# A change to a kernel

A Trainium2 kernel in raw Bass. Each change is traced through the code before it is run; then its result is given, and at the end why.

## The inputs

From the reference program:

~~~python
kernel_name = 'mk_adaln_ffn_d2_seqx_r4_50f7b5'
~~~

The reference program's inputs, by name, type and shape:

~~~text
x: float32 [64, 64, 1024]
cond_512: float32 [64, 128]
L0_cond_weights: float32 [4, 64, 64, 3]
L0_cond_biases: float32 [4, 64]
L0_cond_mod_w: float32 [4, 64, 128]
L0_cond_mod_b: float32 [4, 64]
L0_ffn_identity: float32 [1024, 1024]
L1_cond_weights: float32 [4, 64, 64, 3]
L1_cond_biases: float32 [4, 64]
L1_cond_mod_w: float32 [4, 64, 128]
L1_cond_mod_b: float32 [4, 64]
L1_ffn_W_base: float32 [1024, 1024]
L1_ffn_b_base: float32 [1024]
L1_ffn_lora_A: float32 [16, 8, 1024]
L1_ffn_lora_B: float32 [16, 1024, 8]
L1_ffn_router_W: float32 [16, 1024]
L1_ffn_router_b: float32 [16]
L1_ffn_domain_prior: float32 [16]
L1_ffn_active: int32 [4]
~~~

## The kernel

This version passes the check below. Parts that the changes do not touch are left out, as marked.

~~~python
from contextlib import ExitStack
import concourse.bass as bass
import numpy as np
from concourse import mybir
ALU = mybir.AluOpType
ACT = mybir.ActivationFunctionType
F32 = mybir.dt.float32
F32R = mybir.dt.float32r
I32 = mybir.dt.int32
AX_X = mybir.AxisListType.X
NB, C, L = 64, 64, 1024
P = 128
# ... lines 13 to 15 left out
NL, K = 4, 3
# ... lines 17 to 21 left out
CHUNKS = L // P
SCALE = 1.0 / float(np.sqrt(C * K ** 2))
EPS = 1e-8
BLUR = (0.25, 0.75)
E_TOT, E_ACT, R = 16, 4, 8
ZR = E_ACT * R
NZ = ZR + E_ACT
# ... lines 29 to 33 left out
SCALES = ("s_all", "lam1", "lam1_pairs", "lam2", "lam3", "lam4", "neg4", "beta")
PREP, PREPS = 2, 20
def half(p):
    return slice(C * p, C * p + C)
def ffn_outs(ly, pairs):
    return len(BLOCKS[ly["lora"]]) * (pairs + 1)
def block_outs(ly, pairs, e):
    return len(BLOCKS[ly["lora"]]) * pairs + e + 1
def block_cols(ly, e):
# ... lines 43 to 48 stand in the diff
    with ExitStack() as ctx:
        def sb(name, shape, dt=F32):
            return ctx.enter_context(nc.sbuf_tensor(name, shape, dt))
        def sem(name):
            return ctx.enter_context(nc.semaphore(name))
        bank = [ctx.enter_context(nc.psum_tensor(f"bank{i}", [P, 512], F32)) for i in range(8)]
# ... lines 55 to 60 left out
        ident = sb("ident", [P, P])
# ... lines 62 to 65 left out
        wk = sb("wk", [P, NL, K, 2, C])
        wt = sb("wt", [P, NL, K, C])
        blur_n = sb("blur_n", [P, 6, C])
        blur_t = sb("blur_t", [P, 6, C])
# ... lines 70 to 73 left out
        m1, m2, m3, m4 = mst[:, 0:3], mst[:, 3:7], mst[:, 7:10], mst[:, 10:14]
# ... lines 75 to 82 left out
            return bass.AP(one.tensor, one.offset, [list(one.ap[0]), [one.ap[1][0] + by, 2]] + [list(d) for d in one.ap[2:]])
        x8, y8 = (w[:, 0:2 * NB * (MH + 2)].rearrange("p (e b m) -> p e b m", e=2, b=NB) for w in win)
# ... lines 85 to 97 stand in the diff
        xraw = sb("xraw", [P, 2, L + 2])
        xres = sb("xres", [P, L])
# ... lines 100 to 140 left out
        b_t = f_in[1]
        gate = sb("gate", [P, 16])
# ... lines 143 to 148 stand in the diff
            dict(x=x1, out=a["out"], w=a["L1_cond_weights"], b=a["L1_cond_biases"],
                 mw=a["L1_cond_mod_w"], mb=a["L1_cond_mod_b"], f=a["L1_ffn_W_base"], lora=True),
        ]
        names = ("w_load mw_load params f_load0 f_load1 f_load2 f_load3 modt_acc modt s_acc s_ready w2_acc w2_ready d_acc dvar_ready dsqrt "
                 "wt_acc wt_ready ends_in ends_acc "
                 "edge_ready bias_acc bias_ready fw_acc fw_hi fw_ready chain "
                 "x_load res_load d_made x_hi x_ready w2_hi w2_low v_acc v_hi v_ready u_acc z_own z_hi z_dve z_ready t_acc g_made t_hi "
# ... lines 156 to 168 stand in the diff
            def load_params(ly):
                s = ly["s"]
                for g in range(2):
                    sp.dma_start(w_in[half(g)], ly["w"].rearrange("l o i k -> o l i k")).then_inc(s["w_load"], 16)
# ... lines 173 to 247 left out
        def _(pool):
# ... lines 249 to 263 left out
            for ly in layers:
                s = ly["s"]
                def neighbours(j, ly=ly):
                    s = ly["s"]
                    pool.wait_ge(s["x_load"], 32 * j + 32)
                    for h in range(2):
                        m0, m1 = (xraw[:, h, at:at + L].rearrange("p (n e q) -> p e n q", e=2, q=2)[:, :, :, 0] for at in (0, 2))
                        nc.gpsimd.tensor_tensor(d_f[h][:, :, :], m0, m1, ALU.subtract).then_inc(s["d_made"], 1)
# ... lines 272 to 284 left out
                def edges(j):
                    put_edge(j, 0)
                    put_edge(j, 1)
                def x_next(j):
                    pool.wait_ge(s["t_ready"], 2 * j + 2)
                    pool.wait_ge(s["t_side"], 2 * j + 2)
                    neighbours(j + 1)
                    split_low(j + 1)
                def body(j, last=False):
# ... lines 294 to 300 left out
                for i, (full, hi, lo) in enumerate(((w3_st, w3_h, w3_l), (dn_st, dn_h, dn_l), (w1_st, w1_h, w1_l))):
                    pool.wait_ge(s["split_hi"], i + 1)
                    nc.gpsimd.tensor_tensor(lo[:, :], full.rearrange("p a c -> p (a c)"), hi[:, :].bitcast(F32),
                                            ALU.subtract).then_inc(s["split_ready"], 1)
# ... lines 305 to 315 stand in the diff
        @block.scalar
        def _(act):
            def prep_wt(ly, g):
                act.wait_ge(ly["s"]["wt_acc"], g + 1)
                nc.scalar.copy(wt[:, 2 * g:2 * g + 2, :, :], bank[7][:, 0:2 * K * C].rearrange("p (l k o) -> p l k o", l=2, k=K)
                               ).then_inc(ly["s"]["wt_ready"], 1)
            def prep_sqrt(ly):
                act.wait_ge(ly["s"]["dvar_ready"], 1)
                nc.scalar.activation(dsq, dvar[:, :, :], ACT.Sqrt).then_inc(ly["s"]["dsqrt"], 1)
            def prep_m13(ly):
                act.wait_ge(zs["sta_zero"], 2)
                act.wait_ge(ly["s"]["wt_ready"], 2)
# ... lines 328 to 334 stand in the diff
                    act.wait_ge(layers[0]["s"]["split_ready"], 3)
                for p in range(2):
# ... lines 337 to 348 stand in the diff
                last.then_inc(ly["s"]["mst_ready"], 1)
            def prep_prior():
                act.wait_ge(zs["ln_in"], 1)
                nc.scalar.activation(lnp[:, :], gate[0:E_TOT, 0:1], ACT.Ln).then_inc(zs["ln_ready"], 1)
# ... lines 353 to 358 left out
            def prep(i):
# ... lines 360 to 363 left out
                elif i == 4:
# ... lines 365 to 380 stand in the diff
            def w2_high(ly, j):
                for h in range(2):
                    nc.scalar.activation(w2_h[:, :, h, :], w2_st[:, :, :], ACT.Copy,
                                         scale=ly["lam2"][:, bass.ds(2 * j + h, 1)]).then_inc(ly["s"]["w2_hi"], 1)
            for n, ly in enumerate(layers):
                s = ly["s"]
                s_all, lam1, lam1_pairs, lam2, lam3, lam4, neg4, beta = (ly[k] for k in SCALES)
                if n == 0:
# ... lines 389 to 411 stand in the diff
                    nc.scalar.copy(o_h[h][:, 1:QL + 1], xraw[:, h, 2:L:4])
                    nc.scalar.copy(d_h[h][:, :, 1:QL + 1], d_f[h][:, :, :]).then_inc(s["x_hi"], 1)
                def x_next(j, h, last):
                    act.wait_ge(s["conv_acc"], 2 * j + h + 1)
                    if not last:
                        x_high(ly, j + 1, h)
                    elif not ly["lora"]:
                        x_high(layers[1], 0, h)
                def v_high(j):
                    act.wait_ge(s["v_acc"], j + 1)
                    for h in range(2):
                        nc.scalar.activation(v_h[:, :, h, :], v_ps[:, :, h, :], ACT.Copy,
                                             scale=lam3[:, bass.ds(2 * j + h, 1)]).then_inc(s["v_hi"], 1)
                def z_high(j):
                    act.wait_ge(s["u_acc"], j + 1)
                    for i in range(2):
                        nc.scalar.activation(z_f[half(i), 0, 0:4 - i, :], u_ps[half(0), i::2, :], ACT.Copy,
                                             scale=lam1_pairs[half(0), bass.ds(j, 1)]).then_inc(s["z_own"], 1)
# ... lines 430 to 446 left out
                def sum_scaled(j, h):
                    act.wait_ge(s["p_acc"], 2 * j + h + 1)
                    nc.scalar.activation(conv[h][:, 2:HL - 2:2], comp_ps[h][:, 1:QL - 1], ACT.Identity,
                                         scale=lam4[:, bass.ds(2 * j + h, 1)],
                                         bias=beta[:, bass.ds(2 * j + h, 1)]).then_inc(s["p_scaled"], 1)
                def turned_high(j, first=False):
# ... lines 453 to 462 left out
                def gate_exp(j):
                    act.wait_ge(zs["logit_ready"], j + 1)
                    nc.scalar.activation(gate[:, 8:12], gate[:, 4:8], ACT.Exp).then_inc(zs["exp_ready"], 1)
                def zt_out(j):
                    act.wait_ge(zs["zt_acc"], j + 1)
                    nc.scalar.copy(zt[0:98, :], lora_ps[0:98, 256:256 + P]).then_inc(zs["zt_ready"], 1)
                if n == 0:
# ... lines 470 to 507 stand in the diff
                    if ly["lora"]:
# ... lines 509 to 516 left out
                    x_next(j, 1, last)
# ... lines 518 to 524 stand in the diff
                    act.wait_ge(zs["bb_ready"], 1)
# ... lines 526 to 537 left out
        def _(dve):
            v = nc.vector
            stt = v.scalar_tensor_tensor
# ... lines 541 to 559 left out
            def prep_turned(ly, link):
# ... lines 561 to 564 left out
                v.tensor_copy(wsum_t[:, :, :], bank[7][0:C, :].rearrange("p (l o) -> p l o", l=NL)).then_inc(s["modt"], 1)
            def prep_styles(ly, link):
                s, s_all = ly["s"], ly["s_all"]
                dve.wait_ge(s["s_acc"], 1)
# ... lines 569 to 575 stand in the diff
                v.tensor_scalar(dvar[:, :, :], bank[6][:, 0:NL * NB].rearrange("p (l b) -> p l b", l=NL),
# ... lines 577 to 582 stand in the diff
                link(v.tensor_scalar(dtmp[:, :, :], dtmp[:, :, :], -0.5, 1.5, ALU.mult, ALU.add))
                link(v.tensor_tensor(d_all[:, :, :], dtmp[:, :, :], dsq, ALU.mult))
# ... lines 585 to 598 stand in the diff
                link(v.tensor_scalar(add3[:, :], s_all[:, 3, :], bias[:, 2:3], None, ALU.mult))
            def prep_blur_t(ly, link):
                dve.wait_ge(ly["s"]["wt_ready"], 2)
# ... lines 602 to 605 left out
                link(stt(out=blur_t[:, 1:4, :], in0=w3, scalar=BLUR[1], in1=blur_t[:, 1:4, :], op0=ALU.mult, op1=ALU.add))
                stt(out=blur_t[:, 2:5, :], in0=w3, scalar=BLUR[1], in1=blur_t[:, 2:5, :], op0=ALU.mult, op1=ALU.add
                    ).then_inc(ly["s"]["blur_ready"], 1)
            def prep_blur_n(ly, link):
                w1n = wk[:, 1, :, 0, :]
                for g in range(2):
                    last = v.tensor_scalar(blur_n[:, 3 * g:3 * g + 3, :], w1n, BLUR[0], None, ALU.mult)
                link(last)
                link(stt(out=blur_n[:, 1:4, :], in0=w1n, scalar=BLUR[1], in1=blur_n[:, 1:4, :], op0=ALU.mult, op1=ALU.add))
                stt(out=blur_n[:, 2:5, :], in0=w1n, scalar=BLUR[1], in1=blur_n[:, 2:5, :], op0=ALU.mult, op1=ALU.add
                    ).then_inc(ly["s"]["blur_ready"], 1)
            def prep_w3(ly, link):
                dve.wait_ge(ly["s"]["wt_ready"], 2)
                dve.wait_ge(zs["sta_zero"], 1)
                if ly["lora"]:
                    dve.wait_ge(layers[0]["s"]["split_ready"], 3)
                for p in range(2):
# ... lines 623 to 629 stand in the diff
                    link(stt(out=down[:, at:at + 6, :], in0=blur_t[:, :, :], scalar=tap, in1=down[:, at:at + 6, :],
                             op0=ALU.mult, op1=ALU.add))
                for p in range(2):
                    last = v.tensor_copy(dn_st[half(p), p:5, :], down[half(p), p::2, :])
                link(last)
            def prep_w2(ly):
                v.tensor_copy(w2_st[half(0), 0, :], wt[half(0), 1, 2, :])
                v.tensor_copy(w2_st[half(0), 1, :], wt[half(0), 1, 0, :])
                v.tensor_copy(w2_st[half(1), 0, :], wt[half(1), 1, 1, :]).then_inc(ly["s"]["base_ready"], 1)
            def prep_split(ly, parts):
                for full, hi in ((w3_st, w3_h), (dn_st, dn_h), (w1_st, w1_h))[parts]:
                    if hi is w1_h:
                        dve.wait_ge(ly["s"]["w1_placed"], 1)
                    v.tensor_copy(hi[:, :], full.rearrange("p a c -> p (a c)")).then_inc(ly["s"]["split_hi"], 1)
# ... lines 644 to 649 stand in the diff
                v.tensor_tensor(dst[:, :], bc[2][:, :], add, ALU.add).then_inc(s["bias_ready"], 1)
# ... lines 651 to 684 left out
                v.tensor_copy(const4[:, :], bank[6][:, 256:256 + E_ACT]).then_inc(zs["ar_ready"], 1)
# ... lines 686 to 694 left out
                v.tensor_tensor(b_part[96:97, :], bias_in, bb[96:97, :].bitcast(F32), ALU.subtract).then_inc(zs["bb_ready"], 1)
            def low(dst, ps, lam, high):
                return stt(out=dst, in0=ps, scalar=lam, in1=high.bitcast(F32), op0=ALU.mult, op1=ALU.subtract)
            def w2_low(ly, j):
                for h in range(2):
                    dve.wait_ge(ly["s"]["w2_hi"], 2 * j + h + 1)
                    low(w2_l[:, :, h, :], w2_st[:, :, :], ly["lam2"][:, bass.ds(2 * j + h, 1)], w2_h[:, :, h, :]
                        ).then_inc(ly["s"]["w2_low"], 1)
            def prep(i):
# ... lines 704 to 718 left out
                elif i == 6:
                    prep_roots(ly, link)
# ... lines 721 to 729 stand in the diff
                elif i == 11:
# ... lines 731 to 765 left out
            for n, ly in enumerate(layers):
                s = ly["s"]
                s_all, lam1, lam1_pairs, lam2, lam3, lam4, neg4, beta = (ly[k] for k in SCALES)
                link = linker(n)
                dve.sem_inc(s["ffn_out"], len(BLOCKS[ly["lora"]]))
                if n == 0:
# ... lines 772 to 776 left out
                    v.memset(z_f[half(1), :, 3, :], 0.0)
# ... lines 778 to 792 stand in the diff
                                        ALU.subtract).then_inc(s["fw_ready"], 1)
                def scaled(dst, ps, lam, add, shape, tmp):
                    link(v.tensor_tensor(tmp, ps, lam.broadcast_to(shape), ALU.mult))
                    return v.tensor_tensor(dst, tmp, add.broadcast_to(shape), ALU.add)
                tm = mtmp[:, :]
                def ends_0():
# ... lines 799 to 813 left out
                def ends_1():
                    dve.wait_ge(s["ends_acc"], 1)
                    both = lambda t: t[:, :].unsqueeze(1).unsqueeze(3)
                    scaled(y8[:, :, :, 1:1 + MH], bank[4][:, :].rearrange("p (e b m) -> p e b m", e=2, m=MH), both(lam1), both(add1),
                           [P, 2, NB, MH], tm.rearrange("p (e b m) -> p e b m", e=2, m=MH)).then_inc(s["ends_in"], 1)
                    link(v.memset(z16[:, :, :, 0::2 * MH + 1], 0.0))
                def ends_2():
# ... lines 821 to 829 left out
                    link(v.memset(u16[:, :, :, 0::2 * MH + 1], 0.0))
# ... lines 831 to 837 stand in the diff
                            link(last)
                    last.then_inc(s["ends_in"], 1)
                def ends_4():
# ... lines 841 to 846 left out
                def v_low(j):
                    dve.wait_ge(s["v_hi"], 2 * j + 2)
                    for h in range(2):
                        low(v_l[:, :, h, :], v_ps[:, :, h, :], lam3[:, bass.ds(2 * j + h, 1)], v_h[:, :, h, :]
                            ).then_inc(s["v_ready"], 1)
                def z_low(j):
# ... lines 853 to 878 left out
                        v.tensor_copy(tw[h][half(1), :, :, 1, :], tw[h][half(0), :, :, 0, :].bitcast(F32)).then_inc(s["t_ready"], 1)
# ... lines 880 to 891 left out
                def turned_low(j, part):
                    ks = (slice(0, 6), slice(6, 8))[part]
                    for h in range(2):
                        dve.wait_ge(s["ct_hi"], 4 * j + 2 * part + h + 1)
                        v.tensor_tensor(ct_l[:, ks, h, :], conv_ps[h][:, :].rearrange("p (k o) -> p k o", o=C)[:, ks, :],
                                        ct_h[:, ks, h, :].bitcast(F32), ALU.subtract).then_inc(s["ct_ready"], 1)
                GSTEPS = 7
                def gates(j):
# ... lines 900 to 905 left out
                    v.tensor_scalar(gate[:, 4:8], gate[:, 0:4], gate[:, 12:13], None, ALU.subtract).then_inc(zs["logit_ready"], 1)
# ... lines 907 to 913 left out
                    v.tensor_copy(zcat[:, 2 * ZR:3 * ZR].bitcast(F32R), za[:, :])
# ... lines 915 to 939 stand in the diff
                    w2_low(ly, 1)
# ... lines 941 to 944 left out
                    conv_out(0, 0)
# ... lines 946 to 968 stand in the diff
                    if ly["lora"]:
# ... lines 970 to 978 left out
                    turned_low(j, 0)
# ... lines 980 to 986 stand in the diff
                    with dve.Fori(PREP + PREPS, NPAIR - 1) as j:
# ... lines 988 to 997 left out
        def _(pe):
            mm = nc.tensor.matmul
# ... lines 1000 to 1003 left out
            flat = lambda t: t.rearrange("p q c -> p (q c)")
# ... lines 1005 to 1029 left out
            def prep_first_turns(ly):
# ... lines 1031 to 1033 left out
                pe.wait_ge(s["w2_ready"], 2)
                prep_wt(ly, 0)
            def prep_demod(ly):
                s = ly["s"]
                pe.wait_ge(s["wt_ready"], 1)
# ... lines 1039 to 1052 stand in the diff
                              stop=(k == steps[0][-1]))
                last.then_inc(s["bias_acc"], 1)
# ... lines 1055 to 1139 left out
            def ffn_ranks(j):
                ly = layers[1]
                pe.wait_ge(zs["zt_ready"], j + 1)
                for e, (lo, hi) in enumerate(BLOCKS[True]):
                    _, skip = block_cols(ly, e)
                    mm(ffn_ps[e][:, skip:skip + hi - lo], zt[0:98, :], bb[0:98, lo:hi], start=False, stop=True,
                       skip_group_check=True).then_inc(ly["s"]["ffn_acc"], 1)
            for n, ly in enumerate(layers):
# ... lines 1148 to 1155 left out
                    prep_demod(ly)
                def turn_weights(g0, g1):
# ... lines 1158 to 1165 stand in the diff
                                pe.wait_ge(zs["bb_ready"], 1)
                            else:
                                pe.wait_ge(s["dvar_ready"], 1)
                                pe.wait_ge(s["wt_ready"], 2)
                        for k in range(4):
                            ck = 4 * (g % 2) + k
# ... lines 1172 to 1180 stand in the diff
                        last = mm(bank[4][:, :], flat(m1[:, sh, :, :]), x8[:, :, :, sh:sh + MH].rearrange("p e b m -> p (e b) m"),
                                  start=(sh == 0), stop=(sh == 2))
# ... lines 1183 to 1203 stand in the diff
                            last = mm(out4[:, :, e, :], flat(m4[:, i, :, :]), u16[:, e, :, MH * e + i:MH * e + i + 3:2],
                                      start=(e == 0 and i == 0), stop=(i == 3), skip_group_check=True)
                    last.then_inc(s["ends_acc"], 1)
                def stage_v(j):
                    pe.wait_ge(s["w2_low"], 2 * j + 2)
                    for g in range(2):
                        last = three(comp_ps[0][:, 2 * C * g:2 * C * g + 4 * C], w3_h[:, 2 * C * g:2 * C * g + P],
                                     w3_l[:, 2 * C * g:2 * C * g + P], flat4(w2_h), flat4(w2_l), g == 0, g == 1)
                    last.then_inc(s["v_acc"], 1)
                def stage_u(j):
                    pe.wait_ge(s["v_ready"], 2 * j + 2)
                    for g in range(3):
                        last = three(comp_ps[1][:, C * g:C * (g + 5)], flat(v_h[:, g, :, :]), flat(v_l[:, g, :, :]),
                                     dn_h[:, :], dn_l[:, :], g == 0, g == 2)
                    last.then_inc(s["u_acc"], 1)
                def stage_t(j):
# ... lines 1220 to 1228 left out
                def stage_conv(j, h, first=False):
                    pe.wait_ge(s["t_ready"], 2 * j + h + 1)
                    pe.wait_ge(s["t_side"], 2 * j + h + 1)
                    pe.wait_ge(s["x_ready"], 2 * j + h + 1)
                    for i, slot in enumerate((G0, G1, 4)):
                        last = conv_tap(h, comp_ps[h][:, 0:QL], slot, o_h[h][:, i:i + QL], o_l[h][:, i:i + QL], i == 0, i == 2)
# ... lines 1235 to 1240 stand in the diff
                        last = conv_tap(h, conv_ps[h][:, QL:2 * QL], slot, d_h[h][:, 1, i:i + QL], d_l[h][:, 1, i:i + QL], False, i == 1)
                    last.then_inc(s["conv_acc"], 1)
                def stage_turn(j):
                    for h in range(2):
                        pe.wait_ge(s["c_mid"], 2 * j + h + 1)
                        pe.wait_ge(s["c_edge"], 2 * j + h + 1)
                        for k in range(HL // P):
                            last = nc.tensor.transpose(conv_ps[h][:, k * P:(k + 1) * P], conv[h][:, k * P:(k + 1) * P], ident[:, :])
                        last.then_inc(s["ct_acc"], 1)
                def turn_z(j):
                    if ly["lora"]:
                        pe.wait_ge(zs["zcat_ready"], j + 1)
                        nc.tensor.transpose(lora_ps[:, 256:256 + P], zcat[:, :], ident[:, :]).then_inc(zs["zt_acc"], 1)
# ... lines 1254 to 1307 stand in the diff
                        stage_v(j)
# ... lines 1309 to 1324 left out
                def body_lora(j, composed=False):
# ... lines 1326 to 1338 left out
                    stage_turn(j)
# ... lines 1340 to 1346 stand in the diff
                        body(j)
# ... lines 1348 to 1372 left out
~~~

## The check

Each version is built for the chip and then run in the instruction-level simulator with its race detector on. The run must end, and the outputs must be finite and agree with the reference within bounds. A version can fail by a data race, a semaphore race, a deadlock, NaN or inf, wrong values, a read of memory that it has not written, or a refusal by the build. The simulator fills memory that was never written with NaN and refuses most reads of bytes that still belong to an earlier tile. The race detector takes semaphore waits and drains, with what follows from them, as order. Queue order serves between TensorE's matmuls and transposes, except in the row-tile case below; on another engine it does not order a compute instruction's write after an earlier compute instruction's read, whatever the distance. It also counts as data races, when nothing orders them, two engines on one PSUM bank and 32-partition quadrant, reads included; two matmuls from different row tiles of one tiling mode into one bank and quadrant; and two Pool instructions in which different Q7 cores both read or both write the same 16 partitions, the cores being counted from each operand's start partition. A wait on an engine's compute instruction covers its earlier compute instructions. Most reads of SBUF or PSUM bytes last written under another tensor's name are refused, padding included.

## Change 1, to the kernel above

~~~diff
--- before.py
+++ after.py
@@ -43,6 +43,10 @@
     lo, hi = BLOCKS[ly["lora"]][e]
     first = ly["lora"] and not e
     return slice(lo + (0 if first else NZ), hi + NZ), (NZ if first else 0)
+def own(ly, g):
+    return not ly["lora"] and g % 2 == 0
+def low_count(ly, g):
+    return g + 1 if ly["lora"] else (g + 1) // 2
 def stores(pairs):
     return 16 * pairs + 16
 def build(nc, a):
@@ -85,13 +89,11 @@
         z16, u16 = (w[:, :].rearrange("p (e b m) -> p e b m", e=2, b=NB) for w in win)
         mtmp = sb("mtmp", [P, 512])
         wsum_t = mtmp[0:C, :].rearrange("i (l o) -> i l o", l=NL)
-        ssq = blur_n[:, 0:NL, :]
-        bc = [blur_n[:, i, :] for i in range(3)]
-        dtmp = ssq
         dvar = wsum
         dsq, d_all = (mtmp[:, i * NL * NB:(i + 1) * NL * NB].rearrange("p (l b) -> p l b", l=NL) for i in range(2))
         style_in = mtmp[0:NB, 0:STYLE]
         edge = sb("edge", [P, NB, 2, 2])
+        scratches = (edge[:, :, :, :].rearrange("p b g m -> p (b g m)").rearrange("p (l c) -> p l c", l=NL), blur_n[:, 0:NL, :])
         f_in = [sb(f"f_in{i}", [P, L]) for i in range(2)]
         fw_h = sb("fw_h", [P, CHUNKS, ROW], F32R)
         fw_l = sb("fw_l", [P, CHUNKS, ROW], F32R)
@@ -143,6 +145,7 @@
         za = sb("za", [P, ZR])
         zcat = sb("zcat", [P, P])
         zt = sb("zt", [P, P], F32R)
+        neg_id = zt
         layers = [
             dict(x=a["x"], out=x1, w=a["L0_cond_weights"], b=a["L0_cond_biases"],
                  mw=a["L0_cond_mod_w"], mb=a["L0_cond_mod_b"], f=a["L0_ffn_identity"], lora=False),
@@ -156,13 +159,14 @@
                  "t_ready blur_ready base_ready w1_placed mst_ready split_hi split_ready t_lo t_side p_acc p_scaled conv_acc c_mid c_edge ct_acc ct_hi ct_ready ffn_acc ffn_out stored").split()
         for n, ly in enumerate(layers):
             ly["s"] = {k: sem(f"{k}_{n}") for k in names}
-            ly["bias_ps"] = bank[5 + n]
+            ly["bias_ps"] = (bank[2], bank[6])[n]
+            ly["scratch"] = scratches[n]
             ly["s_all"] = sb(f"s_all{n}", [P, NL, NB])
             for k, width in (("lam1", NB), ("lam1_pairs", NPAIR), ("lam2", NB + 2), ("lam3", NB), ("lam4", NB), ("neg4", NB), ("beta", NB)):
                 ly[k] = sb(f"{k}_{n}", [P, width])
         zs = {k: sem(k) for k in (
             "style_load style_acc pack_ready lora_in ident_made bias_row_moved ln_in ln_ready sel_ready bt_acc bt_ready ar_acc "
-            "lora_late ar_ready bb_acc bb_ready z_acc logit_ready exp_ready zcat_ready zt_acc zt_ready gate_step sta_zero").split()}
+            "fw_rest fw_own lora_late ar_ready bb_acc bb_ready z_acc logit_ready exp_ready zcat_ready zt_acc zt_ready gate_step sta_zero").split()}
         block = ctx.enter_context(nc.Block())
         @block.sync
         def _(sp):
@@ -305,11 +309,18 @@
                 if not ly["lora"]:
                     neighbours(0)
                     split_low(0)
-                x_next(0)
-                pool.wait_ge(s["edge_ready"], 1)
-                if ly is not layers[0]:
+                if ly["lora"]:
+                    x_next(0)
+                    pool.wait_ge(s["edge_ready"], 1)
                     pool.wait_ge(layers[0]["s"]["ct_acc"], 2 * NPAIR)
-                edges(0)
+                    edges(0)
+                else:
+                    pool.wait_ge(s["t_ready"], 2)
+                    pool.wait_ge(s["t_side"], 2)
+                    neighbours(1)
+                    pool.wait_ge(s["edge_ready"], 1)
+                    edges(0)
+                    split_low(1)
                 with pool.Fori(1, NPAIR - 1) as j:
                     body(j)
                 body(NPAIR - 1, True)
@@ -328,7 +339,8 @@
                 m13 = mst[:, :, :, :].rearrange("p (g i) q c -> p g i q c", g=2)[:, :, 0:3]
                 for p in range(2):
                     nc.scalar.copy(m13[half(p), :, 1, p, :], wt[half(p), 0::2, 1, :])
-                    nc.scalar.copy(m13[half(p), :, 1 - p:3 - p, 1 - p, :], wt[half(p), 0::2, 0::2, :])
+                    last = nc.scalar.copy(m13[half(p), :, 1 - p:3 - p, 1 - p, :], wt[half(p), 0::2, 0::2, :])
+                last.then_inc(ly["s"]["mst_ready"], 1)
             def prep_w1(ly):
                 act.wait_ge(ly["s"]["w2_ready"], 2)
                 if ly["lora"]:
@@ -337,12 +349,15 @@
                     last = nc.scalar.copy(w1_st[half(p), p:p + 3, :], wk[half(p), 0, :, 0, :])
                 last.then_inc(ly["s"]["w1_placed"], 1)
             def prep_m4(ly, ps):
-                act.wait_ge(ly["s"]["blur_ready"], 1)
+                act.wait_ge(ly["s"]["blur_ready"], 2)
                 for p in ps:
                     for q in range(2):
-                        nc.scalar.copy(m4[half(p), q:q + 3, q, :], blur_t[half(p), p::2, :])
+                        last = nc.scalar.copy(m4[half(p), q:q + 3, q, :], blur_t[half(p), p::2, :])
+                if 1 in ps:
+                    last.then_inc(ly["s"]["mst_ready"], 1)
             def prep_m2(ly):
-                act.wait_ge(ly["s"]["blur_ready"], 2)
+                act.wait_ge(zs["sta_zero"], 2)
+                act.wait_ge(ly["s"]["blur_ready"], 1)
                 for p in range(2):
                     last = nc.scalar.copy(m2[half(p), p:p + 3, :, :].rearrange("p i z c -> p (i z c)"),
                                           blur_n[half(p), :, :].rearrange("p n c -> p (n c)"))
@@ -365,16 +380,16 @@
                     prep_wt(ly, 1)
                 elif i == 5:
                     prep_sqrt(ly)
-                elif i == 6:
-                    prep_m13(ly)
                 elif i == 7:
                     prep_w1(ly)
                 elif i == 9:
+                    prep_m2(ly)
+                elif i == 10:
+                    prep_m13(ly)
+                elif i == 11:
                     prep_m4(ly, (0,))
-                elif i == 10:
+                elif i == 12:
                     prep_m4(ly, (1,))
-                elif i == 11:
-                    prep_m2(ly)
                 elif i == PREPS:
                     act.wait_ge(ly["s"]["base_ready"], 2)
                     w2_high(ly, 0)
@@ -389,23 +404,34 @@
                     nc.scalar.dma_start(style_in, a["cond_512"]).then_inc(zs["style_load"], 16)
                     for g in range(2):
                         nc.scalar.dma_start(mw_in[half(g)], ly["mw"].rearrange("l c s -> c l s")).then_inc(s["mw_load"], 16)
+                    act.wait_ge(zs["ident_made"], 2)
+                    nc.scalar.activation(gate[0:1, 15:16], ident[0:1, 0:1], ACT.Sqrt)
                     act.wait_ge(zs["style_acc"], 1)
                     nc.scalar.copy(style_t[:, :], bank[5][:, 0:NB]).then_inc(s["modt"], 1)
+                    nc.scalar.activation(neg_id[:, :], ident[:, :], ACT.Copy, scale=-1.0)
                     act.wait_ge(s["modt_acc"], 1)
                     nc.scalar.copy(mw_t, bank[6][:, :].rearrange("p (l c) -> p l c", l=NL)).then_inc(s["modt"], 1)
                     act.wait_ge(s["w2_acc"], 1)
                     nc.scalar.copy(wsum_t[:, :, :], bank[7][0:C, :].rearrange("p (l o) -> p l o", l=NL)).then_inc(s["modt"], 1)
+                    prep_m2(ly)
                     prep_wt(ly, 0)
                     prep_wt(ly, 1)
+                    prep_m13(ly)
                     prep_sqrt(ly)
-                    prep_m13(ly)
                     prep_w1(ly)
-                    prep_m4(ly, (0, 1))
                 def fw_high(g0, g1):
                     for g in range(g0, g1):
                         act.wait_ge(s["fw_acc"], g + 1)
                         dst = fw_h[:, 4 * (g % 2):4 * (g % 2) + 4, NZ + (g // 2) * P:NZ + (g // 2 + 1) * P]
                         nc.scalar.copy(dst, bank[6 + g % 2][:, :].rearrange("p (k e) -> p k e", k=4)).then_inc(s["fw_hi"], 1)
+                def fw_own(g):
+                    act.wait_ge(zs["fw_rest"], g // 2 + 1)
+                    nc.scalar.copy(fw_l[:, 0:4, NZ + (g // 2) * P:NZ + (g // 2 + 1) * P],
+                                   bank[6][:, :].rearrange("p (k e) -> p k e", k=4)).then_inc(zs["fw_own"], 1)
+                def fw_halves(g):
+                    fw_high(g, g + 1)
+                    if own(ly, g):
+                        fw_own(g)
                 def x_high(ly, j, h):
                     s = ly["s"]
                     act.wait_ge(s["d_made"], 2 * j + h + 1)
@@ -470,38 +496,49 @@
                     fw_high(0, 2)
                     act.wait_ge(s["base_ready"], 2)
                     w2_high(ly, 0)
-                    prep_m2(ly)
-                v_high(0)
-                z_high(0)
-                if n == 0:
-                    fw_high(2, 4)
-                w2_high(ly, 1)
-                if n == 0:
+                    if own(ly, 0):
+                        fw_own(0)
+                    v_high(0)
+                    prep_m4(ly, (0, 1))
+                    fw_halves(2)
+                    z_high(0)
+                    fw_halves(3)
                     x_high(ly, 0, 0)
                     x_high(ly, 0, 1)
-                t_high(0)
-                if n:
+                    w2_high(ly, 1)
+                    fw_halves(4)
+                    t_high(0)
+                    fw_halves(5)
+                    act.wait_ge(s["bias_ready"], 3)
+                    sum_scaled(0, 0)
+                    fw_halves(6)
+                    fw_halves(7)
+                    sum_scaled(0, 1)
+                    x_next(0, 0, False)
+                    x_next(0, 1, False)
+                    for g in range(8, 12):
+                        fw_halves(g)
+                    turned_high(0, True)
+                    for g in range(12, 16):
+                        fw_halves(g)
+                else:
+                    v_high(0)
+                    z_high(0)
+                    w2_high(ly, 1)
+                    t_high(0)
                     sum_scaled(0, 0)
                     fw_high(0, 4)
-                    g = 4
-                else:
+                    v_high(1)
                     fw_high(4, 6)
-                    act.wait_ge(s["bias_ready"], 3)
-                    sum_scaled(0, 0)
-                    g = 6
-                v_high(1)
-                fw_high(g, g + 2)
-                sum_scaled(0, 1)
-                fw_high(g + 2, g + 4 + 2 * n)
-                g += 2 + 2 * n
-                fw_high(g + 2, g + 4)
-                z_high(1)
-                w2_high(ly, 2)
-                x_next(0, 0, False)
-                x_next(0, 1, False)
-                fw_high(g + 4, g + 8)
-                turned_high(0, True)
-                t_high(1)
+                    sum_scaled(0, 1)
+                    fw_high(6, 10)
+                    z_high(1)
+                    w2_high(ly, 2)
+                    x_next(0, 0, False)
+                    x_next(0, 1, False)
+                    fw_high(10, 16)
+                    turned_high(0, True)
+                    t_high(1)
                 def body(j, step=None, composed=False, last=False):
                     if not composed:
                         compose_high(j, step)
@@ -518,7 +555,7 @@
                     if ly["lora"]:
                         zt_out(j - 1)
                     turned_high(j)
-                body(1, None, True)
+                body(1, None, n == 1)
                 if n == 0:
                     for step in range(PREPS):
                         body(PREP + step, step)
@@ -569,7 +606,7 @@
                 dve.wait_ge(s["params"], 16 * (4 if ly["lora"] else 6))
                 link(v.tensor_tensor(s_all[:, :, :], bank[6][:, 0:NL * NB].rearrange("p (l b) -> p l b", l=NL),
                                      modb[:, :].unsqueeze(2).broadcast_to([P, NL, NB]), ALU.add))
-                v.tensor_tensor(ssq[:, :, :], s_all[:, :, :], s_all[:, :, :], ALU.mult).then_inc(s["s_ready"], 1)
+                v.tensor_tensor(ly["scratch"], s_all[:, :, :], s_all[:, :, :], ALU.mult).then_inc(s["s_ready"], 1)
             def prep_scales(ly):
                 s = ly["s"]
                 dve.wait_ge(s["d_acc"], 1)
@@ -577,6 +614,7 @@
                                 SCALE * SCALE, EPS, ALU.mult, ALU.add).then_inc(s["dvar_ready"], 1)
             def prep_roots(ly, link):
                 dve.wait_ge(ly["s"]["dsqrt"], 1)
+                dtmp = ly["scratch"]
                 link(v.reciprocal(dsq, dsq))
                 link(v.tensor_tensor(dtmp[:, :, :], dsq, dsq, ALU.mult))
                 link(v.tensor_tensor(dtmp[:, :, :], dtmp[:, :, :], dvar[:, :, :], ALU.mult))
@@ -585,14 +623,15 @@
             def prep_tables(ly, link):
                 s = ly["s"]
                 s_all, lam1, lam1_pairs, lam2, lam3, lam4, neg4, beta = (ly[k] for k in SCALES)
+                stt(out=lam2[:, 0:NB], in0=s_all[:, 1, :], scalar=SCALE, in1=s_all[:, 2, :], op0=ALU.mult, op1=ALU.mult
+                    ).then_inc(s["base_ready"], 1)
                 stt(out=lam1[:, :], in0=d_all[:, 0, :], scalar=SCALE, in1=d_all[:, 1, :], op0=ALU.mult, op1=ALU.mult)
                 for h in range(2):
                     stt(out=lam1_pairs[half(h), :], in0=d_all[half(h), 0, h::2], scalar=SCALE, in1=d_all[half(h), 1, h::2],
                         op0=ALU.mult, op1=ALU.mult)
-                stt(out=lam2[:, 0:NB], in0=s_all[:, 1, :], scalar=SCALE, in1=s_all[:, 2, :], op0=ALU.mult, op1=ALU.mult)
                 stt(out=lam3[:, :], in0=d_all[:, 2, :], scalar=SCALE, in1=s_all[:, 3, :], op0=ALU.mult, op1=ALU.mult)
                 v.tensor_scalar(neg4[:, :], d_all[:, 3, :], -0.5 * SCALE, None, ALU.mult)
-                v.tensor_scalar(lam4[:, :], d_all[:, 3, :], 0.5 * SCALE, None, ALU.mult).then_inc(s["base_ready"], 1)
+                v.tensor_scalar(lam4[:, :], d_all[:, 3, :], 0.5 * SCALE, None, ALU.mult)
                 v.tensor_scalar(add1[:, :], d_all[:, 1, :], bias[:, 0:1], None, ALU.mult)
                 v.tensor_scalar(add2[:, :], s_all[:, 2, :], bias[:, 1:2], 2.0, ALU.mult, ALU.mult)
                 v.tensor_scalar(add2q[:, :], s_all[:, 2, :], bias[:, 1:2], 0.25, ALU.mult, ALU.mult)
@@ -623,7 +662,7 @@
                     last = v.tensor_copy(w3_st[half(p), p:p + 3, :], wt[half(p), 2, :, :])
                 link(last)
             def prep_down(ly, link):
-                dve.wait_ge(ly["s"]["blur_ready"], 1)
+                dve.wait_ge(ly["s"]["blur_ready"], 2)
                 v.memset(down[:, 6:9, :], 0.0)
                 link(v.tensor_scalar(down[:, 0:6, :], blur_t[:, :, :], BLUR[0], None, ALU.mult))
                 for at, tap in ((1, BLUR[1]), (2, BLUR[1]), (3, BLUR[0])):
@@ -644,6 +683,7 @@
             def prep_bias(ly, link, i):
                 s = ly["s"]
                 dve.wait_ge(s["bias_acc"], i + 1)
+                bc = [ly["scratch"][:, k, :] for k in range(3)]
                 lam, add, dst = ((ly["lam2"][:, 0:NB], add2[:, :], bc[0]), (ly["lam3"][:, :], add3[:, :], bc[1]),
                                  (ly["lam4"][:, :], bias[:, 3:4].broadcast_to([P, NB]), ly["beta"]))[i]
                 link(v.tensor_tensor(bc[2][:, :], ly["bias_ps"][:, 0:NB], lam, ALU.mult))
@@ -721,9 +761,9 @@
                 elif i == 7:
                     prep_tables(ly, link)
                 elif i == 8:
+                    prep_blur_n(ly, link)
+                elif i == 9:
                     prep_blur_t(ly, link)
-                elif i == 9:
-                    prep_blur_n(ly, link)
                     prep_w3(ly, link)
                 elif i == 10:
                     prep_down(ly, link)
@@ -778,15 +818,12 @@
                     link(v.memset(bb[:, :].bitcast(F32), 0.0))
                     prep_squares(ly, link)
                     prep_kernels(ly, range(NL))
+                    prep_blur_n(ly, link)
                     prep_styles(ly, link)
-                    prep_blur_t(ly, link)
-                    prep_w3(ly, link)
-                    prep_scales(ly)
-                    prep_w2(ly)
-                    prep_roots(ly, link)
-                    prep_tables(ly, link)
                 def fw_low(g0, g1):
                     for g in range(g0, g1):
+                        if own(ly, g):
+                            continue
                         dve.wait_ge(s["fw_hi"], g + 1)
                         at = (slice(None), slice(4 * (g % 2), 4 * (g % 2) + 4), slice(NZ + (g // 2) * P, NZ + (g // 2 + 1) * P))
                         v.tensor_tensor(fw_l[at], bank[6 + g % 2][:, :].rearrange("p (k e) -> p k e", k=4), fw_h[at].bitcast(F32),
@@ -831,7 +868,7 @@
                 def ends_3():
                     dve.wait_ge(s["ends_acc"], 3)
                     for e in range(2):
-                        last = scaled(u16[:, e, :, 1 + 3 * e:6 + 3 * e], bank[2 + e][:, 0:5 * NB].rearrange("p (b m) -> p b m", m=5),
+                        last = scaled(u16[:, e, :, 1 + 3 * e:6 + 3 * e], bank[4 + e][:, 0:5 * NB].rearrange("p (b m) -> p b m", m=5),
                                       lam3[:, :].unsqueeze(2), add3[:, :].unsqueeze(2), [P, NB, 5],
                                       tm[:, 0:5 * NB].rearrange("p (b m) -> p b m", m=5))
                         if e == 0:
@@ -915,25 +952,39 @@
                     glink(v.tensor_copy(zcat[:, 0:ZR].bitcast(F32R), za[:, :]), 7)
                     v.tensor_tensor(zcat[:, ZR:2 * ZR], za[:, :], zcat[:, 0:ZR], ALU.subtract).then_inc(zs["zcat_ready"], 1)
                 if n == 0:
+                    ends_0()
+                    prep_w2(ly)
+                    prep_scales(ly)
+                    prep_w3(ly, link)
                     prep_split(ly, slice(0, 1))
+                    prep_roots(ly, link)
+                    prep_tables(ly, link)
                     w2_low(ly, 0)
+                    prep_blur_t(ly, link)
                     prep_down(ly, link)
-                    prep_split(ly, slice(1, 3))
-                    prep_blur_n(ly, link)
+                    prep_split(ly, slice(1, 2))
                     v_low(0)
-                    ends_0()
+                    prep_split(ly, slice(2, 3))
+                    ends_1()
                     fw_low(0, 2)
                     prep_bias(ly, link, 0)
                     z_low(0)
+                    prep_bias(ly, link, 1)
+                    ends_2()
                     fw_low(2, 4)
-                    prep_bias(ly, link, 1)
+                    t_low(0)
+                    prep_bias(ly, link, 2)
+                    ends_3()
+                    fw_low(4, 6)
+                    conv_out(0, 0)
+                    ends_4()
+                    fw_low(6, 8)
+                    conv_out(0, 1)
                     w2_low(ly, 1)
-                    t_low(0)
-                    ends_1()
-                    fw_low(4, 6)
-                    prep_bias(ly, link, 2)
-                    conv_out(0, 0)
-                    g = 6
+                    fw_low(8, 12)
+                    for part in range(2):
+                        turned_low(0, part)
+                    fw_low(12, 16)
                 else:
                     v_low(0)
                     z_low(0)
@@ -946,23 +997,21 @@
                     fw_low(0, 2)
                     ends_1()
                     fw_low(2, 4)
-                    g = 4
-                v_low(1)
-                ends_2()
-                fw_low(g, g + 2 + 2 * n)
-                conv_out(0, 1)
-                g += 2 + 2 * n
-                fw_low(g, g + 2)
-                ends_3()
-                fw_low(g + 2, g + 4)
-                z_low(1)
-                w2_low(ly, 2)
-                fw_low(g + 4, g + 6)
-                ends_4()
-                fw_low(g + 6, g + 8)
-                for part in range(2):
-                    turned_low(0, part)
-                t_low(1)
+                    v_low(1)
+                    ends_2()
+                    fw_low(4, 8)
+                    conv_out(0, 1)
+                    fw_low(8, 10)
+                    ends_3()
+                    fw_low(10, 12)
+                    z_low(1)
+                    w2_low(ly, 2)
+                    fw_low(12, 14)
+                    ends_4()
+                    fw_low(14, 16)
+                    for part in range(2):
+                        turned_low(0, part)
+                    t_low(1)
                 def body(j, step=None, composed=False):
                     if not composed:
                         compose_low(j)
@@ -980,7 +1029,7 @@
                     for e in range(len(BLOCKS[ly["lora"]])):
                         ffn_result(ly, j - 1, e)
                     turned_low(j, 1)
-                body(1, None, True)
+                body(1, None, n == 1)
                 if n == 0:
                     for step in range(PREPS):
                         body(PREP + step, step)
@@ -1039,14 +1088,14 @@
                 prep_wt(ly, 1)
                 pe.wait_ge(s["s_ready"], 1)
                 for l in range(NL):
-                    last = mm(bank[6][:, l * NB:(l + 1) * NB], wsum_t[:, l, :], ssq[half(0), l, :], start=True, stop=True)
+                    last = mm(bank[6][:, l * NB:(l + 1) * NB], wsum_t[:, l, :], ly["scratch"][half(0), l, :], start=True, stop=True)
                 last.then_inc(s["d_acc"], 1)
             def prep_bias(ly, i):
                 s = ly["s"]
+                bc = [ly["scratch"][:, k, :] for k in range(2)]
+                pe.wait_ge(s["mst_ready"], i + 1)
                 if i:
                     pe.wait_ge(s["bias_ready"], i)
-                else:
-                    pe.wait_ge(s["mst_ready"], 1)
                 steps = (((1, 3), m2, add1), (range(3), m3, bc[0]), (range(4), m4, bc[1]))[i]
                 for k in steps[0]:
                     last = mm(ly["bias_ps"][:, 0:NB], flat(steps[1][:, k, :, :]), steps[2][:, :], start=(k == steps[0][0]),
@@ -1158,8 +1207,10 @@
                     for g in range(g0, g1):
                         ec = g // 2
                         pe.wait_ge(s[f"f_load{ec % 4}"], 16 * (ec // 4 + 1))
-                        if g >= 2:
-                            pe.wait_ge(s["fw_ready"], g - 1)
+                        if g >= 2 and own(ly, g - 2):
+                            pe.wait_ge(zs["fw_own"], g // 2)
+                        elif g >= 2:
+                            pe.wait_ge(s["fw_ready"], low_count(ly, g - 2))
                         elif g == 0:
                             if ly["lora"]:
                                 pe.wait_ge(s["bias_ready"], 3)
@@ -1172,9 +1223,20 @@
                             last = nc.tensor.transpose(bank[6 + g % 2][:, k * P:(k + 1) * P],
                                                        f_rows[ec % 4][:, 256 * (ck // 2) + ck % 2:256 * (ck // 2) + 256:2], ident[:, :])
                         last.then_inc(s["fw_acc"], 1)
+                def rest(g):
+                    if own(ly, g):
+                        pe.wait_ge(s["fw_hi"], g + 1)
+                        mm(bank[6][:, :].rearrange("p (k e) -> p k e", k=4), neg_id[:, :],
+                           fw_h[:, 0:4, NZ + (g // 2) * P:NZ + (g // 2 + 1) * P], start=False, stop=True,
+                           skip_group_check=True).then_inc(zs["fw_rest"], 1)
+                def weights(g0, g1):
+                    for g in range(g0, g1):
+                        turn_weights(g, g + 1)
+                        if g % 2:
+                            rest(g - 1)
                 def ends_1():
                     pe.wait_ge(s["ends_in"], 1)
-                    pe.wait_ge(s["mst_ready"], 1)
+                    pe.wait_ge(s["mst_ready"], 2)
                     if n:
                         pe.wait_ge(layers[0]["s"]["ffn_out"], ffn_outs(layers[0], NPAIR))
                     for sh in range(3):
@@ -1183,21 +1245,20 @@
                     last.then_inc(s["ends_acc"], 1)
                 def ends_2():
                     pe.wait_ge(s["ends_in"], 2)
-                    pe.wait_ge(s["bias_ready"], 3)
                     for i, (q, sh) in enumerate(((1, 1), (0, 0), (1, 0), (0, -1))):
                         last = mm(bank[4 + q][:, 0:6 * NB], flat(m2[:, i, :, :]), slide(y8, 1 + sh, 1, 1, 3),
                                   start=(i < 2), stop=(i >= 2))
                     last.then_inc(s["ends_acc"], 1)
                 def ends_3():
                     pe.wait_ge(s["ends_in"], 3)
-                    pe.wait_ge(s["c_mid"], 2)
                     for e in range(2):
                         for sh in range(3):
-                            last = mm(bank[2 + e][:, 0:5 * NB], flat(m3[:, sh, :, :]), z16[:, e, :, 3 * e + sh:3 * e + sh + 5],
+                            last = mm(bank[4 + e][:, 0:5 * NB], flat(m3[:, sh, :, :]), z16[:, e, :, 3 * e + sh:3 * e + sh + 5],
                                       start=(sh == 0), stop=(sh == 2))
                     last.then_inc(s["ends_acc"], 1)
                 def ends_4():
                     pe.wait_ge(s["ends_in"], 4)
+                    pe.wait_ge(s["mst_ready"], 3)
                     out4 = bank[4][:, 0:4 * NB].rearrange("p (b e m) -> p b e m", e=2, m=2)
                     for e in range(2):
                         for i in range(4):
@@ -1235,6 +1296,8 @@
                     last.then_inc(s["p_acc"], 1)
                     if not first:
                         pe.wait_ge(s["ct_ready"], 4 * j)
+                    elif not ly["lora"] and not h:
+                        pe.wait_ge(s["bias_ready"], 3)
                     for i, slot in enumerate((0, 2, 4)):
                         conv_tap(h, conv_ps[h][:, 0:QL], slot, d_h[h][:, 0, i:i + QL], d_l[h][:, 0, i:i + QL], i == 0, i == 2)
                     for i, slot in enumerate((1, 3)):
@@ -1254,54 +1317,64 @@
                 if ly["lora"]:
                     pe.wait_ge(zs["bias_row_moved"], 16)
                 if n == 0:
-                    turn_weights(0, 2)
-                pe.wait_ge(s["split_ready"], 1)
-                stage_v(0)
-                if n == 0:
+                    ends_1()
+                    weights(0, 2)
+                    pe.wait_ge(s["split_ready"], 1)
+                    stage_v(0)
                     prep_bias(ly, 0)
+                    turn_weights(2, 3)
+                    rest(2)
+                    pe.wait_ge(s["split_ready"], 2)
+                    stage_u(0)
+                    prep_bias(ly, 1)
+                    turn_weights(3, 4)
+                    ends_2()
+                    pe.wait_ge(s["split_ready"], 3)
+                    stage_t(0)
+                    turn_weights(4, 5)
+                    rest(4)
+                    prep_bias(ly, 2)
+                    turn_weights(5, 6)
+                    ends_3()
+                    stage_conv(0, 0, True)
+                    weights(6, 8)
+                    ends_4()
+                    stage_conv(0, 1, True)
+                    weights(8, 12)
+                    stage_turn(0)
+                    weights(12, 16)
+                    pe.wait_ge(zs["fw_own"], CHUNKS)
                 else:
+                    pe.wait_ge(s["split_ready"], 1)
+                    stage_v(0)
                     ffn(layers[0], NPAIR - 1, 0, 12)
-                pe.wait_ge(s["split_ready"], 2)
-                stage_u(0)
-                if n == 0:
-                    turn_weights(2, 4)
-                    prep_bias(ly, 1)
-                else:
+                    pe.wait_ge(s["split_ready"], 2)
+                    stage_u(0)
                     ffn(layers[0], NPAIR - 1, 12, 24)
-                pe.wait_ge(s["split_ready"], 3)
-                stage_t(0)
-                if n:
+                    pe.wait_ge(s["split_ready"], 3)
+                    stage_t(0)
                     ffn(layers[0], NPAIR - 1, 24, 48)
                     stage_conv(0, 0, True)
                     turn_weights(0, 2)
                     ends_1()
                     turn_weights(2, 4)
-                    g = 4
-                else:
-                    ends_1()
+                    pe.wait_ge(s["t_ready"], 2)
+                    pe.wait_ge(s["p_scaled"], 1)
+                    stage_v(1)
+                    ends_2()
                     turn_weights(4, 6)
-                    prep_bias(ly, 2)
-                    stage_conv(0, 0, True)
-                    g = 6
-                pe.wait_ge(s["t_ready"], 2)
-                pe.wait_ge(s["p_scaled"], 1)
-                stage_v(1)
-                ends_2()
-                turn_weights(g, g + 2)
-                stage_conv(0, 1, True)
-                turn_weights(g + 2, g + 2 + 2 * n)
-                g += 2 + 2 * n
-                turn_weights(g, g + 2)
-                ends_3()
-                turn_weights(g + 2, g + 4)
-                pe.wait_ge(s["p_scaled"], 2)
-                stage_u(1)
-                turn_weights(g + 4, g + 6)
-                ends_4()
-                turn_weights(g + 6, g + 8)
-                stage_turn(0)
-                stage_t(1)
-                pe.wait_ge(s["fw_ready"], 2 * CHUNKS)
+                    stage_conv(0, 1, True)
+                    turn_weights(6, 10)
+                    ends_3()
+                    turn_weights(10, 12)
+                    pe.wait_ge(s["p_scaled"], 2)
+                    stage_u(1)
+                    turn_weights(12, 14)
+                    ends_4()
+                    turn_weights(14, 16)
+                    stage_turn(0)
+                    stage_t(1)
+                pe.wait_ge(s["fw_ready"], low_count(ly, 2 * CHUNKS - 1))
                 pe.wait_ge(s["edge_ready"], 1)
                 def body(j, step=None, composed=False):
                     if not composed:
@@ -1340,7 +1413,7 @@
                     ffn(ly, j - 1, 60, 72)
                     ffn_ranks(j - 1)
                 if n == 0:
-                    body(1, None, True)
+                    body(1)
                     for step in range(PREPS):
                         body(PREP + step, step)
                     with pe.Fori(PREP + PREPS, NPAIR) as j:
~~~

### Trace

1. Hunks, in order.
- New `own(ly, g)` and `low_count(ly, g)`.
- `ssq`, `bc`, `dtmp` leave `blur_n`. `scratches` gives layer 0 `edge` and layer 1 `blur_n`.
- `neg_id = zt`. `bias_ps` becomes banks 2 and 6 (was 5 and 6). Semaphores `fw_rest` and `fw_own` are new.
- Pool: layer 0 takes `edges(0)` before `split_low(1)`.
- ACT: `mst_ready` now counts three times. `prep_m2` precedes `prep_m13`. `fw_own` and `fw_halves` are new, and the layer 0 opening is reordered.
- DVE: `base_ready` moves to the `lam2` write. `prep_blur_n` comes first, `ends_0` comes early, and `fw_low` skips owned groups. `ends_3` uses banks 4 and 5.
- PE: `rest(g)` is a matmul by `neg_id` onto `bank[6]`. The order is reworked, and `body(1)` of layer 0 is no longer composed.

2. Scratch. `edge` is [P, 64, 2, 2], so 256 fp32 per partition, and NL * C = 256 matches. Does `ends_4` overwrite `edge` while PE still reads `bc[1]`? PE reads it in `prep_bias(ly, 2)`. DVE runs its own `prep_bias(…, 2)` behind `bias_acc` 3 before `ends_3` and `ends_4`. That wait covers the PE read. For layer 1, squares fill `blur_n` before step 8 rewrites it. `prep_bias` writes it again only after `bias_acc` 1, and PE waits for `mst_ready` 1 first, which `prep_m2` posts after its read. This closes.

3. `mst_ready`: `prep_m2` posts 1, `prep_m13` posts 2, and `prep_m4` with p = 1 posts 3. Uses: bias 0 takes m2 at 1, bias 1 takes m3 at 2, bias 2 takes m4 at 3, `ends_1` takes m1 at 2, `ends_4` takes m4 at 3. `blur_ready` 1 is now `blur_n` in both layers and 2 is `blur_t`. The waits in `prep_m2`, `prep_m4` and `prep_down` were changed to match.

4. `base_ready`: `prep_w2` posts one and `lam2` posts one, total 2. Can ACT's `v_high(0)` use `lam3` early? It waits for `v_acc`, PE's `stage_v` waits for `w2_low` 2, and DVE issues `w2_low` after `prep_tables`. A wait on a DVE instruction covers its earlier ones. DVE's own later read of `lam1` and `add1` in `ends_1` follows the `link` calls after the tables. This closes.

5. Bank 2 as `bias_ps`: `stage_conv(0, 0, True)` waits for `bias_ready` 3 before writing `conv_ps[0]`, so the DVE reads are finished. The old `ends_3` on banks 2 and 3 needed `c_mid` 2. It now targets banks 4 and 5, whose `ends_2` readers DVE finished before `ends_in` 3. The PE wait `pe.wait_ge(s["ends_in"], 3)` closes it.

6. Group counts in layer 0. g = 2 waits for `fw_own` 1, g = 4 for 2, g = 14 for 7. g = 3 waits for `low_count(1)` = 1 and g = 15 for `low_count(13)` = 7. The end waits are `low_count(15)` = 8 and `fw_own` CHUNKS = 8. DVE posts for g = 1, 3, …, 15, which is eight, and ACT posts eight. Layer 1 has g + 1 = 16 at the end. The counts agree.

7. Deadlock? First trips:
- PE turns 0 and 1, then `rest(0)` waits for `fw_hi` 1. ACT runs `fw_high(0, 2)`, `w2_high`, `fw_own(0)`.
- PE then runs `stage_v`, bias 0, turn 2 (`fw_own` 1), and `rest(2)` (`fw_hi` 3, from `fw_halves(2)` after `v_high(0)`).
- `stage_u` needs `v_ready` 2. DVE posts it before `ends_1`.
- Turn 3 needs `fw_ready` 1 from `fw_low(0, 2)`, which waits only for `fw_hi` 2.
- Turn 4 and `rest(4)` come after `stage_t`. ACT reaches `fw_halves(4)` before `t_high(0)`, so `t_low(0)` can follow.
- `ends_3`: DVE `ends_2` posts before `fw_low(2, 4)`.
- Middle: turn 7 needs `fw_ready` 3 from `fw_low(4, 6)`. `rest(6)` follows turn 7, and ACT waits in `fw_own(6)` with nothing of turn 7 dependent on it.
- Last: `weights(12, 16)` against ACT's last four and `fw_low(12, 16)`.
- Pool `neighbours(1)` needs `t_ready` 2, `t_side` 2 and `x_load` 64, so `x_next` on ACT proceeds.
No cycle appears in the printed lines.

8. `neg_id` operand. ACT writes all of `zt` as F32R before `fw_hi` is first posted, and PE waits for `fw_hi` g + 1, so the bytes are written. `fw_h[:, 0:4, …]` gives 4 × 128 = 512 columns, one bank. Both operands are F32R in SBUF. `zt_out` rewrites `zt` only in layer 1, behind `zt_acc`. Legal and ordered.

9. What does `rest` accumulate onto? It has `start=False`, so it adds where the written-bit is set and overwrites where it is clear. The bank was filled by four calls `nc.tensor.transpose(bank[6 + g % 2][:, k * P:(k + 1) * P], …)`, k = 0 to 3, with no start argument. The PSUM page of the Trainium skill says a matmul that opens a group clears the bits of the entire 2 KiB bank on the quadrants it writes, leaving data. It describes four 128×128 transposes in one bank, all with that flag, as fine only because nothing accumulates. An fp32 transpose does set its own bits.

10. Follow the bits for g = 0, each transpose being a complete group of its own. k = 0 sets columns 0–127. k = 1 clears the bank and sets 128–255. k = 2 leaves 256–383, and k = 3 leaves only 384–511. `rest(0)` then adds in 384–511, giving full − high as meant. In columns 0–383 it overwrites with −high. Does anything restore the bits between? Between turn 0 and `rest(0)` stands only turn 1, on bank 7. For g = 2 nothing stands between. No line closes this.

11. Effect. `fw_own` copies `bank[6]` to `fw_l[:, 0:4, …]`, so for chunks 0, 1, 2 of every column block the low part is −high. High plus low then gives about zero for those weights, and the layer 0 FFN loses three of eight contraction chunks. The data is finite and ordered, so no race or NaN precedes it. The one uncertain point is the flag the transpose builder sets by default, which the printed lines do not show. Without a clearing flag the sum would land on stale data, since bits set by earlier use of bank 6 would make the transposes add.

12. Contrast in the same code: `ends_4` starts only at `e == 0 and i == 0`, so no later start in it clears the bank's bits. `ffn_ranks` adds with `start=False`, but its earlier writes are in lines left out.

13. Weighing. Counts, bank reuse, scratch aliases and queue orders close. The remaining fault is the accumulation onto four packed transposes, met on every schedule, with a finite wrong `fw_l` in layer 0. The forecast is wrong values, with a reserve for the builder's unseen transpose flag.

Verdict before the run: it gives wrong values (chance of passing: 36 in 100).

### Result

The version failed with a data race.

~~~text
RaceCondition: Single-core race (core 0)
READ(wk) without proper synchronization with prior op WRITE(wk) which is DVE instruction #14, but this READ is only synchronized with DVE instructions through #10.
Prior Instruction I-1846 : DVE TensorCopy out=[dt.float32@wk_set+384:[[1536, 128], [128, 3], [1, 64]]] in=[dt.float32@win0_set+192:[[1280, 128], [1, 3], [3, 64]]] 
Current Instruction I-1852 : DVE TensorScalarPtr out=[dt.float32@blur_n_set:[[384, 128], [1, 192]]] in=[dt.float32@wk_set+384:[[1536, 128], [128, 3], [1, 64]], 0.25] op0=AluOpType.mult reverse0=False op1=AluOpType.bypass reverse1=False apply_transpose=False is_tensor_scalar_addr=False is_scalar_tensor_tensor=False is_tensor_tensor_scan=False negate_second_output=False 
~~~

## Trying a fix

DVE instruction #14, a `TensorCopy` from `win0` into `wk` at offset 384, is not ordered before a DVE `TensorScalarPtr` that reads the same offset with scalar 0.25; that read is ordered only through DVE instruction #10. One layer of `wk` holds 3 * 2 * 64 = 384 elements, so the offset is `wk[:, 1, :, 0, :]`, which is `w1n`, and 0.25 is `BLUR[0]`. The change put `prep_blur_n(ly, link)` straight behind `prep_kernels(ly, range(NL))`, the likely writer. Formerly the links of `prep_styles` and later calls stood between. Queue order does not serve on DVE. A linked instruction that completes between the two would order them. The `s_all` link in `prep_styles` supplies it, so that call should come first. In layer 1 the links of steps 6 and 7 precede step 8.

~~~diff
--- before.py
+++ after.py
@@ -819,6 +819,6 @@
                     prep_squares(ly, link)
                     prep_kernels(ly, range(NL))
+                    prep_styles(ly, link)
                     prep_blur_n(ly, link)
-                    prep_styles(ly, link)
                 def fw_low(g0, g1):
                     for g in range(g0, g1):
~~~

The link on `s_all` waits for a DVE instruction issued after the `wk` copies, so it covers them before `w1n` is read. `prep_styles` waits for `s_acc`, likely fed by the `modt` copies that ACT makes before `prep_m2`, so no cycle is expected. Layer 0 scratch is `edge`, so `blur_n` is untouched by the squares. The larger risk is the accumulation of `rest` onto four transposes, which this race may have hidden. Chance of passing: 46 in 100.

The patched version failed with a data race.

~~~text
RaceCondition: Single-core race (core 0)
READ(wt) without proper synchronization with prior op WRITE(wt) which is Activation instruction #11, but this READ is only synchronized with Activation instructions through #7.
Prior Instruction I-408 : ACT TensorCopy wait:S[wt_acc_0]>=1 out=[dt.float32@wt_set:[[768, 128], [1, 384]]] in=[dt.float32@bank7_set:[[512, 128], [1, 384]]]  update:S[wt_ready_0]++1
Current Instruction I-1871 : DVE TensorCopy out=[dt.float32@w2_st_set:[[128, 64], [1, 64]]] in=[dt.float32@wt_set+320:[[768, 64], [1, 64]]] 
~~~

### A second try, on top of the first

The `wk` race is gone; the run now shows another that it hid. ACT instruction #11 writes the first 384 elements of `wt` behind `wt_acc_0` 1 and posts `wt_ready_0`. The DVE copy reads `wt` at offset 320 = 192 + 128, that is `wt[half(0), 1, 2, :]`, and is ordered with ACT only through #7. It is the first copy of `prep_w2`. The change moved that call before `prep_w3`, whose wait for `wt_ready` 2 used to cover it. `prep_w2` reads layer slot 1 only, so a wait for count 1 is enough. Separately, steps 9 to 11 find that `rest` needs all four blocks of bank 6 marked written. This run does not test it; owned groups get identity matmuls whose `start` clears the bank only at k = 0.

~~~diff
--- before.py
+++ after.py
@@ -673,4 +673,5 @@
                 link(last)
             def prep_w2(ly):
+                dve.wait_ge(ly["s"]["wt_ready"], 1)
                 v.tensor_copy(w2_st[half(0), 0, :], wt[half(0), 1, 2, :])
                 v.tensor_copy(w2_st[half(0), 1, :], wt[half(0), 1, 0, :])
@@ -1221,6 +1222,10 @@
                         for k in range(4):
                             ck = 4 * (g % 2) + k
-                            last = nc.tensor.transpose(bank[6 + g % 2][:, k * P:(k + 1) * P],
-                                                       f_rows[ec % 4][:, 256 * (ck // 2) + ck % 2:256 * (ck // 2) + 256:2], ident[:, :])
+                            dst = bank[6 + g % 2][:, k * P:(k + 1) * P]
+                            src = f_rows[ec % 4][:, 256 * (ck // 2) + ck % 2:256 * (ck // 2) + 256:2]
+                            if own(ly, g):
+                                last = mm(dst, src, ident[:, :], start=(k == 0), stop=True, skip_group_check=True)
+                            else:
+                                last = nc.tensor.transpose(dst, src, ident[:, :])
                         last.then_inc(s["fw_acc"], 1)
                 def rest(g):
~~~

ACT posts `wt_ready` 1 after `prep_m2`, which needs only the `blur_ready` that DVE has already posted, so the wait adds no cycle. A matmul by `ident` gives the same transposed block; k = 1 to 3 overwrite cleared columns and set their bits, so `rest` adds in all 512. The remaining risk is a further missing wait in the reordered opening, such as `ends_0` in left-out lines, possibly over `mtmp`. Chance of passing: 48 in 100.

The patched version passed the check.

The pass confirms that the two added orders close both races; nothing was run on a chip. The patch cures them but gives up `prep_blur_n` ahead of `prep_styles`, so it now also waits for `s_acc` and `params`, which the first race did not call for. The first cure rested on the left-out `linker`. The identity matmuls were not tested alone. "needs only the `blur_ready`" is false: `prep_m2` also waits for `sta_zero` 2.

## Why change 1 failed

In the check, a VectorE read needs a wait or a drain that covers the earlier write, even one by the same engine; both the check and the Trainium skill's VectorE page treat queue order as too little. Before the change `prep_blur_t` also ran ahead of `prep_blur_n`, and its `dve.wait_ge(ly["s"]["wt_ready"], 2)` came back through PE, which waits for `w2_ready` 2 before `prep_wt`, and ACT. The line that posts `w2_ready` is left out; that it follows the `wk` copies is inferred.

That same wait, ahead of the one in `prep_w3`, also protected `prep_w2`. The second rule is that a read of another engine's output needs a wait that covers that write, directly or through a chain of waits, since the engines run independently.

For the chip, the VectorE page says the DRAIN does not make a same-engine read-after-write safe. It also measured that one intervening DVE op removed the stale read. Other DVE instructions may stand between write and read here, so harm from the first race is unclear. The second, between two engines, is not shielded by any queue.

The trace in hindsight. No step visited the read of `wk`. Step 3 noted that "`blur_ready` 1 is now `blur_n` in both layers" and checked only the waits of the helpers that read `blur_n` and `blur_t`. It did not ask whether `wk` was ready, although `prep_w1` on ACT waits for `w2_ready` 2 before it reads `wk`.

Step 11's "ordered, so no race or NaN precedes it" and step 13's "queue orders close" are therefore false.

Step 4 counted `base_ready` but passed over what `prep_w2` reads. The first try's run showed that missing wait as a second race.

The fault forecast in steps 9 to 11, `rest` adding onto four packed transposes, was never run alone. The patched version replaces the transposes of owned groups by identity matmuls that clear the bank only at k = 0, so its pass neither confirms nor refutes that forecast. The transpose's default flag is not printed, and that question stays open.

To carry over. When a helper is moved earlier, list each buffer it reads and find the wait that covers its writer, even if that writer is on the same engine. A wait in a helper that used to run first may have been the only cover.
